# A change to a kernel

A Trainium2 kernel in Tile for eight cores. Each change is traced through the code before it is run; then its result is given, and at the end why.

## The inputs

From the reference program:

~~~python
kernel_name = 'mk_perceiver_d1_seqx_r2_6412f3'
~~~

The reference program's inputs, by name, type and shape, before any split over the cores:

~~~text
x: bfloat16 [1, 512, 1024]
ctx_512: bfloat16 [1, 8192, 256]
L0_xattn_Wq: bfloat16 [1024, 1024]
L0_xattn_Wkv_expand: bfloat16 [2048, 256]
L0_xattn_Wout: bfloat16 [1024, 1024]
L0_attn_w_gate: bfloat16 [5632, 1024]
L0_attn_norm_gate: bfloat16 [1024]
L0_attn_w_down: bfloat16 [1024, 2816]
L0_attn_norm_down: bfloat16 [2816]
L0_ffn_rms_weight: bfloat16 [1024]
L0_ffn_router_w: bfloat16 [1024, 8]
L0_ffn_w_gate: bfloat16 [8, 1024, 512]
L0_ffn_w_up: bfloat16 [8, 1024, 512]
L0_ffn_w_down: bfloat16 [8, 512, 1024]
L0_ffn_sw_gate: bfloat16 [1024, 512]
L0_ffn_sw_up: bfloat16 [1024, 512]
L0_ffn_sw_down: bfloat16 [512, 1024]
~~~

## The kernel

This version passes the check below.

~~~python
from concourse import mybir
import concourse.bass as bass
from concourse.masks import make_identity
BF = mybir.dt.bfloat16
F32 = mybir.dt.float32
I32 = mybir.dt.int32
ALU = mybir.AluOpType
ACT = mybir.ActivationFunctionType
AX = mybir.AxisListType
G = [list(range(8))]
F16 = mybir.dt.float16
MAGIC = 1536.0
ALL = ("core_a", "core_b", "hbm")
CAP = 32
MAN = {mybir.EngineType.PE, mybir.EngineType.DVE, mybir.EngineType.Activation, mybir.EngineType.SP}
def input_shard_spec():
    return {
        "L0_xattn_Wq": (ALL, None),
        "L0_xattn_Wout": (ALL, None),
        "L0_attn_w_down": (None, ALL),
        "L0_attn_norm_down": (ALL,),
    }
def bcast(ap, p):
    return bass.AP(ap.tensor, ap.offset, [[0, p]] + [list(d) for d in ap.ap])
def kernel(tc, ins, outs):
    nc = tc.nc
    pid = nc.sync.partition_id()
    pid_a = nc.scalar.partition_id()
    V, A, T, PL = nc.vector, nc.scalar, nc.tensor, nc.gpsimd
    share = {
        "gn": ("gn", 1), "yb": ("gn", 1),
        "probs": ("R", 1), "yr": ("R", 1),
        "woT": ("W", 1), "xa": ("W", 1),
        "pT": ("J", 1), "zf": ("hn", 1), "maskf": ("z3", 1),
        "xT": ("A", 1), "qx": ("A", 1), "wab": ("WAB", 1), "wdab": ("WAB", 1), "swg": ("WAB", 1),
        "xt": ("xt", 1), "swd": ("xt", 1), "wqc": ("wqc", 1), "z2": ("wqc", 1), "junk": ("junk", 1), "x3": ("junk", 1), "er0": ("A", 1), "er1": ("wqc", 1), "er2": ("wq", 1), "xa0": ("W", 1), "xa1": ("A", 1), "xa2": ("eu", 1), "sd": ("J", 1), "eb0": ("R", 1), "eb1": ("lgu_g", 1), "eb2": ("esgx", 1),
        "fe_g": ("W", 1), "eg": ("eg", 1), "fe_u": ("R", 1), "eu": ("eu", 1), "fe_d": ("gn", 1), "ed": ("ed", 1),
    }
    with tc.sbuf_pool(name="sb", bufs=1) as sb, tc.psum_pool(name="ps", bufs=1) as ps:
        def S(name, shape, dt=BF):
            tag, bufs = share.get(name, (name, 1))
            return sb.tile(shape, dt, name=name, tag=tag, bufs=bufs)
        def SB(name, shape, dt, tag, bufs=2):
            return sb.tile(shape, dt, name=name, tag=tag, bufs=bufs)
        def P(name, shape=None, dt=F32, tag="mm", bufs=5):
            return ps.tile(shape or [128, 512], dt, name=name, tag=tag, bufs=bufs)
        def PT(name, shape):
            return ps.tile(shape, BF, name=name, tag="tp", bufs=2)
        def exch(dst, src, pat, kind, stream=None):
            with tc.collective(replica_groups=G, shared_outs=[dst], sems=1, stream=stream) as cc:
                (r,) = cc.sems
                inc = cc.remote_dma_broadcast_einops(dst, src, remote_sem=r, **{kind: pat})
                cc.wait_inc(r, inc, acquire=[dst])
        def after(inst, dep):
            tc.add_manual_dep(
                inst.ins, dep.ins.name,
                mybir.DependencyInfo(mybir.DependencyClass.Sync, mybir.DependencyReason.DATA),
                reason="hold the load",
            )
        def load(out, in_, dep=None, eng=None):
            i = (eng or nc.sync).dma_start(out=out, in_=in_)
            if dep is not None:
                after(i, dep)
            return i
        lo, hi = slice(0, 64), slice(64, 128)
        halves = (lo, hi)
        region = tc.manual_schedule(engines=MAN)
        region.__enter__()
        zb = S("zb", [128, 512])
        V.memset(zb[:], 0.0)
        def warm(n):
            p = P("warm")
            for _ in range(n):
                T.matmul(p[:], lhsT=zb[:, :128], rhs=zb[:], start=True, stop=True)
        wq = S("wq", [128, 1024])
        load(wq[:], ins["L0_xattn_Wq"][:, :])
        xs = S("xs", [128, 512])
        for h in range(2):
            load(xs[halves[h], :], ins["x"][0][bass.ds(pid_a * 64, 64), 512 * h : 512 * h + 512], eng=nc.scalar)
        dum = S("dum", [1, 1], F32)
        A.activation(dum[:], zb[:1, :1], ACT.Exp)
        ctx = S("ctx", [128, 4, 256])
        load(ctx[:], ins["ctx_512"][0, 0:512, :].rearrange("(a p) f -> p a f", p=128))
        xt = S("xt", [128, 4, 1024])
        ngb = S("ngb", [128, 512])
        load(xt[:, 3, :], ins["x"][0][384:512, :])
        wkv = S("wkv", [128, 2, 256])
        load(wkv[:], ins["L0_xattn_Wkv_expand"].rearrange("(j r) f -> r j f", j=2)[bass.ds(pid * 128, 128), :, :])
        for i in (2, 1, 0):
            load(xt[:, i, :], ins["x"][0][128 * i : 128 * i + 128, :])
        wo = S("wo", [128, 1024])
        load(wo[:], ins["L0_xattn_Wout"][:, :])
        gn = S("gn", [128, 6, 1024])
        wg_in = ins["L0_attn_w_gate"]
        def load_gn(h, part, dep=None):
            r0 = pid * 352 + 2816 * h
            if part == 0:
                load(gn[:, 3 * h : 3 * h + 2, :], wg_in[bass.ds(r0, 256), :].rearrange("(a p) f -> p a f", p=128), dep)
            else:
                load(gn[:96, 3 * h + 2, :], wg_in[bass.ds(r0 + 256, 96), :], dep)
        identf = S("identf", [128, 128], F32)
        make_identity(nc, identf[:])
        ident = S("ident", [128, 128])
        V.tensor_copy(ident[:], identf[:])
        c192 = S("c192", [128, 1], F32)
        PL.memset(c192[:], 192.0)
        ident16 = S("ident16", [128, 128], F16)
        PL.tensor_copy(ident16[:], identf[:])
        mhalf = S("mhalf", [128, 4], F32)
        PL.memset(mhalf[:], -0.5)
        phalf = S("phalf", [128, 4], F32)
        PL.memset(phalf[:], 0.5)
        def power(name, in_ap, n, e):
            o = S(name, [128, n], F32)
            PL.tensor_tensor(out=o[:], in0=in_ap, in1=e[:, :n], op=ALU.pow)
            return o
        def lnstats(name, src):
            st = S(name + "_st", [128, 12], F32)
            V.bn_stats(st[:, 0:6], src)
            V.tensor_copy(st[lo, 6:12], st[hi, 0:6])
            V.tensor_copy(st[hi, 6:12], st[lo, 0:6])
            mv = S(name + "_mv", [128, 2], F32)
            V.bn_aggr(mv[:], st[:])
            return mv
        def transpose_halves(name, src):
            pt = PT(name + "_p", [128, 4, 2, 64])
            for kk in range(4):
                T.transpose(pt[:, kk].rearrange("p h i -> p (h i)"), src[:, 128 * kk : 128 * kk + 128], ident[:])
            o = S(name, [128, 8, 64])
            V.tensor_copy(o[:].rearrange("p (h kk) i -> p kk h i", h=2), pt[:])
            return o
        zf = S("zf", [128, 128], F32)
        PL.memset(zf[:], 0.0)
        maskf = S("maskf", [128, 128], F32)
        PL.affine_select(out=maskf[:], in_=zf[:], pattern=[[-1, 128]], compare_op=ALU.is_ge, fill=-1e30, base=0, channel_multiplier=1)
        mask = S("mask", [128, 128])
        PL.tensor_copy(mask[:], maskf[:])
        onesf = S("onesf", [128, 128], F32)
        PL.memset(onesf[:], 1.0)
        ones = S("ones", [128, 128])
        PL.memset(ones[:], 1.0)
        trif = S("trif", [64, 64], F32)
        PL.affine_select(out=trif[:], in_=onesf[:64, :64], pattern=[[1, 64]], compare_op=ALU.is_gt, fill=0.0, base=0, channel_multiplier=-1)
        tri = S("tri", [64, 64])
        iota = S("iota", [128, CAP], F32)
        PL.iota(iota[:], pattern=[[1, CAP]], base=-1000, channel_multiplier=0, allow_small_or_imprecise_dtypes=True)
        sel = S("sel", [128, 4, 64])
        rsx = S("rsx", [64, 8, 1], F32)
        rsq = S("rsq", [128, 4, 1], F32)
        ln1_st = S("ln1_st", [128, 12], F32)
        mv1 = S("mv1", [128, 2], F32)
        v1 = S("v1", [128, 1], F32)
        warm(7)
        junk = S("junk", [128, 512])
        wqm = S("wqm", [128, 1], F32)
        V.tensor_reduce(out=wqm[:], in_=wq[:], axis=AX.X, op=ALU.add)
        wqc = S("wqc", [128, 1024])
        got_q = V.tensor_scalar(wqc[:], wq[:], 1024.0, wqm[:], op0=ALU.mult, op1=ALU.subtract)
        for h in range(2):
            load(ngb[halves[h], :], bcast(ins["L0_attn_norm_gate"][512 * h : 512 * h + 512], 64), got_q)
        def evac2(dst, pt, n):
            i = V.tensor_copy(dst[:, : n // 2], pt[:, : n // 2])
            A.copy(dst[:, n // 2 :], pt[:, n // 2 :])
            return i
        U16 = mybir.dt.uint16
        ctxT = S("ctxT", [128, 2, 512])
        wqT = S("wqT", [128, 8, 128])
        wkvT = S("wkvT", [128, 2, 2, 128])
        xT = S("xT", [128, 4, 8, 128])
        qT = S("qT", [128, 512])
        kT = S("kT", [128, 512])
        vv = S("vv", [128, 4, 128])
        probs = S("probs", [128, 2, 4, 512])
        nmx = S("nmx", [128, 8], F32)
        nmb = S("nmb", [128, 8], F32)
        ssum = S("ssum", [128, 8], F32)
        rsum = S("rsum", [128, 8], F32)
        dia = S("dia", [128, 8, 128])
        pT = S("pT", [128, 2, 4, 512])
        wab = S("wab", [128, 6, 1024])
        po = P("po", tag="acc", bufs=1)
        po0 = None
        pabs = P("pabs")
        st = {}
        def tr_ctx():
            pt = PT("ctxT_p", [128, 2, 512])
            for k in range(2):
                for a in range(4):
                    T.transpose(pt[:, k, 128 * a : 128 * a + 128], ctx[:, a, 128 * k : 128 * k + 128], ident[:])
            evac2(ctxT, pt, 2)
        marks = []
        def tr_rows(name, dst, src, full=False):
            pt = PT(name, [128, 8, 128])
            for k in range(8):
                T.transpose(pt[:, k, :], src[:, 128 * k : 128 * k + 128], ident[:])
            if full:
                V.tensor_copy(dst, pt[:])
            else:
                marks.append(evac2(dst, pt, 8))
        def tr_wkv():
            pt = PT("wkvT_p", [128, 2, 2, 128])
            for k in range(2):
                for j in range(2):
                    T.transpose(pt[:, k, j, :], wkv[:, j, 128 * k : 128 * k + 128], ident[:])
            V.tensor_copy(wkvT[:], pt[:])
        def tr_x(i):
            tr_rows(f"xT_p{i}", xT[:, i], xt[:, i, :], full=(i <= 1))
        def q_pe(i):
            st["q", i] = P(f"pq{i}", [128, 128])
            for k in range(8):
                T.matmul(st["q", i][:], lhsT=wqT[:, k, :], rhs=xT[:, i, k, :], start=(k == 0), stop=(k == 7))
        def q_ev(i):
            pq = st["q", i]
            return V.tensor_copy(qT[:, 128 * i : 128 * i + 128], pq[:])
        def s_pe(i):
            n = 128 * (i + 1)
            for h in range(2):
                hp = halves[h]
                p_s = P(f"s{h}{i}") if i > 0 or h > 0 else P(f"s{h}{i}", [128, 128], tag="tp", bufs=2)
                T.matmul(p_s[:, :n], lhsT=qT[hp, 128 * i : n], rhs=kT[hp, 0:n], start=True, stop=False)
                T.matmul(p_s[:, n - 128 : n], lhsT=ident[:], rhs=mask[:], start=False, stop=True)
                st["s", i, h] = p_s
        def mx(i):
            n = 128 * (i + 1)
            for h in range(2):
                c = 2 * i + h
                V.tensor_reduce(out=nmx[:, c : c + 1], in_=st["s", i, h][:, :n], axis=AX.X, op=ALU.max, negate=True)
            if i == 3:
                V.tensor_copy(rsq[lo], rsx[:, 0::2])
                V.tensor_copy(rsq[hi], rsx[:, 1::2])
            V.tensor_scalar_mul(nmb[:, 2 * i : 2 * i + 2], nmx[:, 2 * i : 2 * i + 2], rsq[:, i, :])
        def ex(i):
            n = 128 * (i + 1)
            for h in range(2):
                c = 2 * i + h
                A.activation(probs[:, h, i, :n], st["s", i, h][:, :n], ACT.Exp, bias=nmb[:, c : c + 1], scale=rsq[:, i, :], accum_out=ssum[:, c : c + 1])
        def rc(i):
            V.reciprocal(rsum[:, 2 * i : 2 * i + 2], ssum[:, 2 * i : 2 * i + 2])
            for h in range(2):
                c = 2 * i + h
                (PL if i > 2 else V).tensor_scalar(dia[:, c, :], ident[:], rsum[:, c : c + 1], None, op0=ALU.mult)
        def tp_pe(i):
            for h in range(2):
                c = 2 * i + h
                if h == 0 or i > 1:
                    bank = P(f"pt{h}{i}")
                p_t = bank if i > 1 else bank[:, 256 * h : 256 * h + 256]
                for j in range(i + 1):
                    T.matmul(p_t[:, 128 * j : 128 * j + 128], lhsT=probs[:, h, i, 128 * j : 128 * j + 128], rhs=dia[:, c, :], start=True, stop=True)
                st["t", i, h] = p_t
        def ev_p(i):
            n = 128 * (i + 1)
            if i > 0:
                A.copy(pT[:, 0, i, :n], st["t", i, 0][:, :n])
            else:
                V.tensor_copy(pT[:, 0, i, :n], st["t", i, 0][:, :n])
            A.copy(pT[:, 1, i, :n], st["t", i, 1][:, :n])
        def p_v(i):
            nonlocal po0
            if i == 0:
                po0 = P("po0", [128, 128], tag="tp", bufs=2)
            for j in range(i + 1):
                for h in range(2):
                    o = po[halves[h], 128 * i : 128 * i + 128] if i > 0 else po0[halves[h], :]
                    T.matmul(o, lhsT=vv[:, j, 64 * h : 64 * h + 64], rhs=pT[:, h, i, 128 * j : 128 * j + 128], start=(j == 0), stop=(j == i))
        def abs_and(i):
            p = 96 if i % 3 == 2 else 128
            V.tensor_scalar(wab[:p, i, :].bitcast(U16), gn[:p, i, :].bitcast(U16), 0x7FFF, None, op0=ALU.bitwise_and)
        def abs_pe(i):
            p = 96 if i % 3 == 2 else 128
            for c in range(2):
                T.matmul(pabs[:], lhsT=ones[:p, :], rhs=wab[:p, i, 512 * c : 512 * c + 512], start=(i == 0 and c == 0), stop=False)
        tr_ctx()
        V.bn_stats(ln1_st[:, 0:6], xs[:])
        tr_rows("wqT_p", wqT, wqc)
        V.tensor_copy(ln1_st[lo, 6:12], ln1_st[hi, 0:6])
        V.tensor_copy(ln1_st[hi, 6:12], ln1_st[lo, 0:6])
        tr_x(3)
        V.bn_aggr(mv1[:], ln1_st[:])
        V.tensor_scalar(v1[:], mv1[:, 1:2], 1e-5, 64.0 * 2.0**20, op0=ALU.add, op1=ALU.mult)
        rs1 = power("rs1", v1[:], 1, mhalf)
        exch(rsx[:], rs1[:64], "R p f -> S p R f", "repeat")
        tr_wkv()
        for h in range(2):
            for part in range(2):
                if h + part == 0:
                    load_gn(h, part, marks[1])
        q_pe(3)
        q_ev(3)
        pk = P("pk")
        for k in range(2):
            T.matmul(pk[:], lhsT=wkvT[:, k, 0, :], rhs=ctxT[:, k, :], start=(k == 0), stop=(k == 1))
        A.copy(kT[:], pk[:])
        tr_x(2)
        for h in range(2):
            for part in range(2):
                if h + part > 0:
                    load_gn(h, part, marks[2])
        s_pe(3)
        mx(3)
        for j in (2, 5):
            PL.memset(gn[96:128, j, :], 0.0)
        woT_l = S("woT_l", [128, 8, 128])
        pt = PT("woT_p", [128, 8, 128])
        for k in range(8):
            T.transpose(pt[:, k, :], wo[:, 128 * k : 128 * k + 128], ident[:])
        A.copy(woT_l[:], pt[:])
        woT = S("woT", [128, 8, 8, 128])
        exch(woT[:], woT_l[:], "R p k o -> S p R k o", "repeat")
        ex(3)
        q_pe(2)
        q_ev(2)
        tr_x(1)
        s_pe(2)
        mx(2)
        pv = P("pv", [128, 4, 128])
        for a in range(4):
            for k in range(2):
                T.matmul(pv[:, a, :], lhsT=ctxT[:, k, 128 * a : 128 * a + 128], rhs=wkvT[:, k, 1, :], start=(k == 0), stop=(k == 1))
        A.copy(vv[:], pv[:])
        ex(2)
        q_pe(1)
        hold = q_ev(1)
        wdn = S("wdn", [128, 8, 352])
        wdab = S("wdab", [128, 8, 352])
        load(wdn[:], ins["L0_attn_w_down"].rearrange("(a p) f -> p a f", p=128), hold)
        ndb = S("ndb", [128, 352])
        load(ndb[:], bcast(ins["L0_attn_norm_down"][:], 128), hold)
        rwb = S("rwb", [128, 512])
        for h in range(2):
            load(rwb[halves[h], :], bcast(ins["L0_ffn_rms_weight"][512 * h : 512 * h + 512], 64), hold)
        rtw = S("rtw", [128, 8, 8])
        load(rtw[:], ins["L0_ffn_router_w"].rearrange("(a p) e -> p a e", p=128), hold)
        rc(3)
        tr_x(0)
        s_pe(1)
        mx(1)
        tp_pe(3)
        q_pe(0)
        q_ev(0)
        ev_p(3)
        ex(1)
        rc(2)
        s_pe(0)
        mx(0)
        ex(0)
        tp_pe(2)
        rc(1)
        ev_p(2)
        p_v(3)
        tp_pe(1)
        rc(0)
        ev_p(1)
        tp_pe(0)
        abs_and(0)
        ev_p(0)
        p_v(2)
        p_v(1)
        at = S("at", [128, 8, 64])
        V.tensor_copy(at[:, 2:8], po[:, 128:512].rearrange("p (s t) -> p s t", s=6))
        p_v(0)
        V.tensor_copy(at[:, 0:2], po0[:].rearrange("p (s t) -> p s t", s=2))
        aT = S("aT", [128, 8, 64])
        exch(aT[:], at[:], "R p S t -> S p R t", "rearrange", stream="a")
        wacc = S("wacc", [128, 2], F32)
        for i in range(3, 5):
            A.activation(wab[:, i, :], gn[:, i, :], ACT.Abs, accum_out=wacc[:, i - 3 : i - 2])
        for i in (1, 2, 5):
            abs_and(i)
        for i in (0, 1, 2, 5):
            abs_pe(i)
        T.matmul(pabs[:, 0:2], lhsT=onesf[:], rhs=wacc[:], start=False, stop=True)
        region.__exit__(None, None, None)
        region = tc.manual_schedule(engines=MAN | {mybir.EngineType.Pool})
        region.__enter__()
        wst = S("wst", [128, 1], F32)
        A.activation(junk[:, :512], pabs[:], ACT.Copy, accum_out=wst[:])
        wsta = S("wsta", [128, 8], F32)
        exch(wsta[:], wst[:], "R p f -> S p (R f)", "repeat")
        A.activation(dum[:], zb[:1, :1], ACT.Silu)
        def wmean(name, allsum, n):
            s = S(name + "_s", [128, 1], F32)
            V.tensor_reduce(out=s[:], in_=allsum, axis=AX.X, op=ALU.add)
            m = S(name + "_m", [128, 3], F32)
            V.tensor_scalar(m[:, 0:1], s[:], 1.0 / n, 1e-5, op0=ALU.mult, op1=ALU.max)
            V.reciprocal(m[:, 1:2], m[:, 0:1])
            V.tensor_scalar_mul(m[:, 2:3], m[:, 0:1], -1.0)
            return m
        def tern_clip(w, m):
            return V.tensor_scalar(w, w, m[:, 2:3], m[:, 0:1], op0=ALU.max, op1=ALU.min)
        def tern_round(w, m):
            return V.tensor_scalar(w, w, m[:, 1:2], 192.0, op0=ALU.mult, op1=ALU.add)
        V.scalar_tensor_tensor(out=tri[:], in0=identf[:64, :64], scalar=-1000.0, in1=trif[:], op0=ALU.mult, op1=ALU.add)
        mod16 = S("mod16", [128, 16], F32)
        V.tensor_reduce(out=mod16[:], in_=identf[:].rearrange("q (r p) -> q p r", p=16), axis=AX.X, op=ALU.add)
        mine8 = S("mine8", [128, 8], F32)
        V.tensor_reduce(out=mine8[:], in_=identf[:].rearrange("q (r p) -> q r p", p=16), axis=AX.X, op=ALU.add)
        div4 = S("div4", [64, 16], F32)
        V.tensor_reduce(out=div4[:], in_=identf[:64, :64].rearrange("q (j t) -> q j t", t=4), axis=AX.X, op=ALU.add)
        mod4 = S("mod4", [64, 4], F32)
        V.tensor_reduce(out=mod4[:], in_=identf[:64, :64].rearrange("q (j t) -> q t j", t=4), axis=AX.X, op=ALU.add)
        rep4 = S("rep4", [64, 128], F32)
        PL.tensor_copy(rep4[:].rearrange("i (r j) -> i r j", r=8), div4[:].unsqueeze(1).to_broadcast([64, 8, 16]))
        PL.memset(sel[:], 0.0)
        for t in range(4):
            PL.tensor_copy(sel[:, t, t::4], mod16[:])
        gnA, gnB = gn[:, :, 0:512], gn[:, :, 512:1024]
        x2 = S("x2", [128, 512], F32)
        py = P("py", tag="acc", bufs=1)
        T.matmul(py[:], lhsT=ident[:], rhs=xs[:], start=True, stop=False)
        for k in range(8):
            for h in range(2):
                mm = T.matmul(py[halves[h], :], lhsT=aT[:, k, :], rhs=woT[:, 4 * h : 4 * h + 4, k, :], start=False, stop=(k == 7))
                if k + h == 0:
                    got_aT = mm
        eg = S("eg", [128, 8, 512])
        load(eg[:], ins["L0_ffn_w_gate"][bass.ds(pid, 1)].rearrange("o (a p) f -> p (o a) f", p=128), got_aT)
        eu = S("eu", [128, 8, 512])
        load(eu[:], ins["L0_ffn_w_up"][bass.ds(pid, 1)].rearrange("o (a p) f -> p (o a) f", p=128), got_aT)
        ed = S("ed", [128, 4, 1024])
        edv = ins["L0_ffn_w_down"][bass.ds(pid, 1)].rearrange("o (a p) f -> p (o a) f", p=128)
        ql = S("ql", [128, 9, 64])
        qlf = ql[:, 8, 0:16].bitcast(F32)
        wsd = S("wsd", [128, 1], F32)
        A.activation(wdab[:], wdn[:], ACT.Abs, accum_out=wsd[:])
        V.memset(ql[:, 8, :], 0.0)
        pwd = P("pwd", [128, 1])
        T.matmul(pwd[:], lhsT=onesf[:], rhs=wsd[:], start=True, stop=True)
        A.copy(qlf[:, 4:5], pwd[:])
        mv2 = lnstats("ln2", py[:])
        v2 = S("v2", [128, 1], F32)
        PL.tensor_scalar(v2[:], mv2[:, 1:2], 1.0 + 1e-8, 1e-13, op0=ALU.mult, op1=ALU.add)
        sq2 = power("sq2", v2[:], 1, phalf)
        fl2 = S("fl2", [128, 1], F32)
        PL.tensor_scalar(fl2[:], sq2[:], 1e-5, 0.0, op0=ALU.mult, op1=ALU.add)
        c2 = power("c2", v2[:], 1, mhalf)
        z2 = S("z2", [128, 512], F32)
        V.scalar_tensor_tensor(out=z2[:], in0=py[:], scalar=mv2[:, 0:1], in1=ngb[:], op0=ALU.subtract, op1=ALU.mult)
        am2 = S("am2", [128, 2], F32)
        V.tensor_reduce(out=am2[:, 0:1], in_=z2[:], axis=AX.X, op=ALU.max, apply_absolute_value=True)
        wg_s = S("wg_s", [128, 1], F32)
        V.tensor_reduce(out=wg_s[:], in_=wsta[:], axis=AX.X, op=ALU.add)
        V.tensor_scalar(am2[lo, 1:2], am2[hi, 0:1], fl2[hi], 1.0 / 127.0, op0=ALU.max, op1=ALU.mult)
        V.tensor_scalar(am2[hi, 1:2], am2[lo, 0:1], fl2[lo], 1.0 / 127.0, op0=ALU.max, op1=ALU.mult)
        wmg = S("wmg", [128, 3], F32)
        V.tensor_scalar(wmg[:, 0:1], wg_s[:], 1.0 / (5632 * 1024), 1e-5, op0=ALU.mult, op1=ALU.max)
        a2 = S("a2", [128, 1], F32)
        V.scalar_tensor_tensor(out=a2[:], in0=am2[:, 0:1], scalar=1.0 / 127.0, in1=am2[:, 1:2], op0=ALU.mult, op1=ALU.max)
        V.reciprocal(wmg[:, 1:2], wmg[:, 0:1])
        for j in range(3, 6):
            A.activation(gn[:, j, 0:512], gn[:, j, 0:512], ACT.Identity, scale=wmg[:, 1:2], bias=c192[:])
        sc2 = S("sc2", [128, 1], F32)
        V.reciprocal(sc2[:], a2[:])
        V.tensor_scalar_mul(wmg[:, 2:3], wmg[:, 0:1], -1.0)
        qn = S("qn", [128, 512], F16)
        V.tensor_scalar(qn[:], z2[:], sc2[:], MAGIC, op0=ALU.mult, op1=ALU.add)
        dq1 = S("dq1", [64, 4], F32)
        V.tensor_scalar(dq1[:], mod4[:], a2[:64], c2[:64], op0=ALU.mult, op1=ALU.mult)
        pqt = ps.tile([128, 4, 2, 64], F16, name="qnT_p", tag="tp", bufs=2)
        for kk in range(4):
            T.transpose(pqt[:, kk].rearrange("p h i -> p (h i)"), qn[:, 128 * kk : 128 * kk + 128], ident16[:])
        pdq = P("pdq", [128, 4])
        T.matmul(pdq[:], lhsT=rep4[:], rhs=dq1[:], start=True, stop=True)
        A.copy(qlf[:, 0:4], pdq[:])
        A.copy(x2[:], py[:])
        mkw = S("mkw", [128, 8], F32)
        V.tensor_scalar_add(ql[:, 0:8, :].rearrange("p (h kk) i -> p kk h i", h=2), pqt[:], -MAGIC)
        qx = S("qx", [128, 9, 8, 64])
        qxf = qx[:, 8, :, 0:16].bitcast(F32)
        exch(qx[:].bitcast(F32), ql[:].bitcast(F32), "R p k t -> S p k R t", "repeat")
        warm(8)
        got_b = tern_round(gn[:, 0:3, 0:512], wmg)
        V.tensor_scalar(gnA, gnA, 191.0, 193.0, op0=ALU.max, op1=ALU.min)
        tern_clip(gnB, wmg)
        load(ed[:], edv, got_b)
        swg = S("swg", [128, 8, 512])
        load(swg[:], ins["L0_ffn_sw_gate"].rearrange("(a p) f -> p a f", p=128), got_b)
        swu = S("swu", [128, 8, 512])
        load(swu[:], ins["L0_ffn_sw_up"].rearrange("(a p) f -> p a f", p=128), got_b)
        V.tensor_scalar_mul(mkw[:], mine8[:], wmg[:, 0:1])
        tern_round(gnB, wmg)
        gT = S("gT", [128, 8, 2, 352])
        def gate_T(k):
            pt = PT(f"gT_p{k}", [128, 2, 352]) if k % 2 == 0 else P(f"gT_p{k}", [128, 2, 352], BF)
            for h in range(2):
                for j in range(3):
                    n = 128 if j < 2 else 96
                    T.transpose(pt[:, h, 128 * j : 128 * j + n], gn[:n, 3 * h + j, 128 * k : 128 * k + 128], ident[:n, :n])
            if k in (2, 4, 6):
                V.tensor_scalar_add(gT[:, k, :, :], pt[:], -192.0)
            else:
                A.activation(gT[:, k, :, :], pt[:], ACT.Copy, bias=-192.0)
        for k in range(8):
            gate_T(k)
        dqm = S("dqm", [128, 4, 8], F32)
        V.tensor_tensor(out=dqm[:], in0=qxf[:, :, 0:4].rearrange("p r t -> p t r"), in1=mkw[:].unsqueeze(1).to_broadcast([128, 4, 8]), op=ALU.mult)
        dqa = S("dqa", [128, 4], F32)
        V.tensor_reduce(out=dqa[:], in_=dqm[:], axis=AX.X, op=ALU.add)
        wmd = wmean("wmd", qxf[:, :, 4], 2816 * 1024)
        tern_clip(wdn[:], wmd)
        tern_round(wdn[:], wmd)
        hw = S("hw", [128, 4, 352], F32)
        fst = S("fst", [128, 4, 2], F32)
        fsa = S("fsa", [128, 4, 8, 2], F32)
        s3 = S("s3", [128, 4], F32)
        dq3 = S("dq3", [128, 4], F32)
        hqT = S("hqT", [128, 4, 3, 128])
        hq = S("hq", [128, 4, 352], F16)
        yb = S("yb", [128, 4, 1024])
        yr = S("yr", [128, 4, 1024])
        marks.clear()
        dT = S("dT", [128, 3, 1024])
        def down_T(j):
            n = 128 if j < 2 else 96
            pt = P(f"dT_p{j}", [128, 1024], BF)
            for a in range(8):
                T.transpose(pt[:n, 128 * a : 128 * a + 128], wdn[:, a, 128 * j : 128 * j + n], ident[:])
            A.activation(dT[:n, j, :], pt[:n, :], ACT.Copy, bias=-192.0)
        def ffn1(t):
            pg = P(f"pg{t}", [128, 352])
            pu = P(f"pu{t}", [128, 352])
            for k in range(8):
                l = qx[:, k, :, :].rearrange("p r t -> p (r t)")[:, t::4]
                mm = T.matmul(pg[:], lhsT=l, rhs=gT[:, k, 0, :], start=(k == 0), stop=(k == 7))
                if k == 0:
                    marks.append(mm)
                T.matmul(pu[:], lhsT=l, rhs=gT[:, k, 1, :], start=(k == 0), stop=(k == 7))
            return pg, pu
        def post1_a(t, pg, pu):
            sg = SB(f"sg{t}", [128, 352], F32, "sg")
            A.activation(sg[:], pg[:], ACT.Silu, scale=dqa[:, t : t + 1])
            hh = SB(f"hh{t}", [128, 352], F32, "hh")
            V.scalar_tensor_tensor(out=hh[:], in0=pu[:], scalar=dqa[:, t : t + 1], in1=sg[:], op0=ALU.mult, op1=ALU.mult)
            st["hh", t] = hh
        def post1_b(t):
            hh = st["hh", t]
            jk = SB(f"jk{t}", [128, 352], BF, "jk")
            A.activation(jk[:], hh[:], ACT.Square, accum_out=fst[:, t, 0:1])
            V.tensor_mul(hw[:, t, :], hh[:], ndb[:])
            V.tensor_reduce(out=fst[:, t, 1:2], in_=hw[:, t, :], axis=AX.X, op=ALU.max, apply_absolute_value=True)
        def post1(t, pg, pu):
            post1_a(t, pg, pu)
            post1_b(t)
        def send_stats(t0, t1):
            exch(fsa[:, t0:t1], fst[:, t0:t1], "R p t f -> S p t R f", "repeat")
        def stats_a(t0, t1):
            n = t1 - t0
            ssq = S(f"ssq{t0}", [128, n], F32)
            V.tensor_reduce(out=ssq[:], in_=fsa[:, t0:t1, :, 0], axis=AX.X, op=ALU.add)
            v3 = S(f"v3{t0}", [128, n], F32)
            V.tensor_scalar(v3[:], ssq[:], 1.0 / 2816, 1e-8, op0=ALU.mult, op1=ALU.add)
            st["r3", t0] = power(f"r3{t0}", v3[:], n, mhalf)
            st["v3", t0] = v3
            amx = S(f"amx{t0}", [128, n], F32)
            V.tensor_reduce(out=amx[:], in_=fsa[:, t0:t1, :, 1], axis=AX.X, op=ALU.max)
            st["amx", t0] = amx
        def stats_b(t0, t1):
            n = t1 - t0
            v3, r3, amx = st["v3", t0], st["r3", t0], st["amx", t0]
            sq3 = S(f"sq3{t0}", [128, n], F32)
            V.scalar_tensor_tensor(out=sq3[:], in0=v3[:], scalar=1e-5 / 127.0, in1=r3[:], op0=ALU.mult, op1=ALU.mult)
            a3 = S(f"a3{t0}", [128, n], F32)
            V.scalar_tensor_tensor(out=a3[:], in0=amx[:], scalar=1.0 / 127.0, in1=sq3[:], op0=ALU.mult, op1=ALU.max)
            V.reciprocal(s3[:, t0:t1], a3[:])
            V.scalar_tensor_tensor(out=dq3[:, t0:t1], in0=a3[:], scalar=wmd[:, 0:1], in1=r3[:], op0=ALU.mult, op1=ALU.mult)
        def quant(t):
            return V.tensor_scalar(hq[:, t, :], hw[:, t, :], s3[:, t : t + 1], MAGIC, op0=ALU.mult, op1=ALU.add)
        def tr_h(t):
            pt = ps.tile([128, 3, 128], F16, name=f"hq_p{t}", tag="tp", bufs=2)
            for j in range(3):
                n = 128 if j < 2 else 96
                T.transpose(pt[:n, j, :], hq[:, t, 128 * j : 128 * j + n], ident16[:])
            st["h", t] = pt
        def ev_h(t, on_act=False):
            pt = st["h", t]
            if on_act:
                A.activation(hqT[:, t, 0:2, :], pt[:, 0:2, :], ACT.Copy, bias=-MAGIC)
            else:
                V.tensor_scalar_add(hqT[:, t, 0:2, :], pt[:, 0:2, :], -MAGIC)
            A.activation(hqT[:96, t, 2, :], pt[:96, 2, :], ACT.Copy, bias=-MAGIC)
        def ffn2_pe(t, *hfs):
            for hf in hfs or range(2):
                pd = P(f"pd{t}{hf}")
                for j in range(3):
                    n = 128 if j < 2 else 96
                    T.matmul(pd[:], lhsT=hqT[:n, t, j, :], rhs=dT[:n, j, 512 * hf : 512 * hf + 512], start=(j == 0), stop=(j == 2))
                st["d", t, hf] = pd
        def ffn2_ev(t):
            A.mul(yb[:, t, 0:512], st["d", t, 0][:], dq3[:, t : t + 1])
            if t < 2:
                A.mul(yb[:, t, 512:1024], st["d", t, 1][:], dq3[:, t : t + 1])
            else:
                V.tensor_scalar_mul(yb[:, t, 512:1024], st["d", t, 1][:], dq3[:, t : t + 1])
        def send_y(cc, t0, t1):
            r = cc.sems[t0 // 2]
            inc = cc.remote_dma_broadcast_einops(yr[:, t0:t1], yb[:, t0:t1], remote_sem=r, rearrange="R (S p) t f -> S (R p) t f")
            cc.wait_inc(r, inc, acquire=[yr[:, t0:t1]])
        p0 = ffn1(0)
        post1(0, *p0)
        p1 = ffn1(1)
        post1(1, *p1)
        send_stats(0, 2)
        down_T(0)
        p2 = ffn1(2)
        post1(2, *p2)
        down_T(1)
        p3 = ffn1(3)
        send_stats(2, 3)
        stats_a(0, 2)
        stats_b(0, 2)
        quant(0)
        quant(1)
        post1_a(3, *p3)
        down_T(2)
        pz = P("pz", tag="acc", bufs=1)
        T.matmul(pz[:], lhsT=identf[:], rhs=x2[:], start=True, stop=False)
        tr_h(0)
        tr_h(1)
        ev_h(0, True)
        post1_b(3)
        stats_a(2, 3)
        send_stats(3, 4)
        ev_h(1)
        ffn2_pe(0)
        stats_b(2, 3)
        quant(2)
        ffn2_ev(0)
        tr_h(2)
        ffn2_pe(1)
        stats_a(3, 4)
        ev_h(2)
        ffn2_ev(1)
        stats_b(3, 4)
        quant(3)
        ffn2_pe(2, 0)
        tr_h(3)
        ev_h(3)
        ffn2_pe(2, 1)
        with tc.collective(replica_groups=G, shared_outs=[yr[:, 0:2], yr[:, 2:4]], sems=2) as cc:
            send_y(cc, 0, 2)
            ffn2_ev(2)
            ffn2_pe(3)
            ffn2_ev(3)
            send_y(cc, 2, 4)
        for t in range(2):
            for h in range(2):
                T.matmul(pz[halves[h], :], lhsT=sel[:, t, :], rhs=yr[:, t, 512 * h : 512 * h + 512], start=False, stop=False)
        warm(5)
        x3 = S("x3", [128, 512], F32)
        for t in range(2, 4):
            for h in range(2):
                T.matmul(pz[halves[h], :], lhsT=sel[:, t, :], rhs=yr[:, t, 512 * h : 512 * h + 512], start=False, stop=(t == 3))
        warm(5)
        mv3 = lnstats("ln3", pz[:])
        v4 = S("v4", [128, 1], F32)
        PL.tensor_scalar(v4[:], mv3[:, 1:2], 1.0 + 1e-6, 1e-11, op0=ALU.mult, op1=ALU.add)
        c3 = power("c3", v4[:], 1, mhalf)
        z3 = S("z3", [128, 512])
        V.scalar_tensor_tensor(out=z3[:], in0=pz[:], scalar=mv3[:, 0:1], in1=rwb[:], op0=ALU.subtract, op1=ALU.mult)
        got_x3 = A.copy(x3[:], pz[:])
        swd = S("swd", [128, 4, 1024])
        load(swd[:], ins["L0_ffn_sw_down"].rearrange("(a p) f -> p a f", p=128), got_x3)
        hT = transpose_halves("hT", z3)
        hn = S("hn", [128, 512])
        V.tensor_scalar_mul(hn[:], z3[:], c3[:])
        plg = P("plg", [128, 8], tag="tp", bufs=2)
        for k in range(8):
            for h in range(2):
                T.matmul(plg[halves[h], :], lhsT=hT[:, k, :], rhs=rtw[:, k, :], start=(k == 0), stop=(k == 7))
        warm(1)
        l8 = S("l8", [128, 8], F32)
        V.max(l8[:], plg[:])
        mk = S("mk", [128, 8])
        V.tensor_scalar(mk[:], plg[:], l8[:, 1:2], None, op0=ALU.is_ge)
        rk = P("rk", [128, 8], tag="tp", bufs=2)
        for h in range(2):
            T.matmul(rk[halves[h], :], lhsT=tri[:], rhs=mk[:64, :], start=True, stop=True)
        warm(2)
        pm_ = S("pmat", [128, 8, CAP])
        V.tensor_tensor(
            out=pm_[:],
            in0=iota[:].unsqueeze(1).to_broadcast([128, 8, CAP]),
            in1=rk[:].unsqueeze(2).to_broadcast([128, 8, CAP]),
            op=ALU.is_equal,
        )
        ovs = S("ovs", [64, 8], F32)
        V.scalar_tensor_tensor(out=ovs[:], in0=rk[:64], scalar=CAP - 1000.5, in1=mk[:64], op0=ALU.is_gt, op1=ALU.mult)
        ovc = S("ovc", [64, 1], F32)
        V.tensor_reduce(out=ovc[:], in_=ovs[:], axis=AX.X, op=ALU.max)
        sd = S("sd", [128, 8, 8, CAP])
        for kp in range(4):
            pdsp = P(f"pdsp{kp}", [128, 2, 8, CAP])
            for kk in range(2):
                k = 2 * kp + kk
                h, c = k // 4, k % 4
                T.matmul(pdsp[:, kk], lhsT=hn[halves[h], 128 * c : 128 * c + 128], rhs=pm_[halves[h], :, :], start=True, stop=True)
            o = sd[:, :, 2 * kp : 2 * kp + 2, :].rearrange("p e k s -> p k e s")
            if kp % 2 == 0:
                V.tensor_copy(o, pdsp[:])
            else:
                A.copy(o, pdsp[:])
        pov = P("pov", [1, 1])
        T.matmul(pov[:], lhsT=ovc[:], rhs=onesf[:64, 0:1], start=True, stop=True)
        ovi = S("ovi", [1, 1], I32)
        V.tensor_copy(ovi[:], pov[:])
        rd = S("rd", [128, 8, 8, CAP])
        exch(rd[:], sd[:], "R p S k s -> S p R k s", "rearrange")
        def gu_pe(name, wg, wu):
            p = P(name)
            for k in range(8):
                T.matmul(p[lo, :], lhsT=hT[:, k, :], rhs=wg[:, k, :], start=(k == 0), stop=(k == 7))
                T.matmul(p[hi, :], lhsT=hT[:, k, :], rhs=wu[:, k, :], start=(k == 0), stop=(k == 7))
            return p
        def gu_act(name, p):
            g = SB(name + "g", [64, 512], F32, "lgu_g", 1)
            A.activation(g[:], p[lo, :], ACT.Silu, scale=c3[:64])
            hh = SB(name + "h", [64, 512], BF, "lgu_h" if name == "psh" else "hn", 1)
            V.scalar_tensor_tensor(out=hh[:], in0=p[hi, :], scalar=c3[64:128], in1=g[:], op0=ALU.mult, op1=ALU.mult)
            return hh
        def down_tr(name, hh):
            pt = PT(name + "_p", [128, 4, 64])
            for f in range(4):
                T.transpose(pt[:, f, :], hh[:, 128 * f : 128 * f + 128], ident[:64, :64])
            hhT = SB(name + "T", [128, 4, 64], BF, name + "T", 1)
            V.tensor_copy(hhT[:], pt[:])
            return hhT
        psh = gu_pe("psh", swg, swu)
        dl = S("dl", [128, 1], F32)
        V.tensor_scalar(dl[:], l8[:, 0:1], l8[:, 1:2], c3[:], op0=ALU.subtract, op1=ALU.mult)
        th = S("th", [128, 1], F32)
        A.activation(th[:], dl[:], ACT.Tanh, scale=0.5)
        w1 = S("w1", [128, 1], F32)
        V.tensor_scalar(w1[:], th[:], 0.5, 0.5, op0=ALU.mult, op1=ALU.add)
        w2 = S("w2", [128, 1], F32)
        V.tensor_scalar(w2[:], th[:], -0.5, 0.5, op0=ALU.mult, op1=ALU.add)
        wa = S("wa", [128, 8], F32)
        V.tensor_scalar(wa[:], plg[:], l8[:, 0:1], w1[:], op0=ALU.is_equal, op1=ALU.mult)
        wb = S("wb", [128, 8], F32)
        V.tensor_scalar(wb[:], plg[:], l8[:, 1:2], w2[:], op0=ALU.is_equal, op1=ALU.mult)
        V.tensor_add(wa[:], wa[:], wb[:])
        pw = S("pw", [64, 8, CAP])
        V.tensor_tensor(out=pw[:], in0=pm_[:64], in1=wa[:64].unsqueeze(2).to_broadcast([64, 8, CAP]), op=ALU.mult)
        wov = S("wov", [128, 8], F32)
        V.scalar_tensor_tensor(out=wov[:], in0=rk[:], scalar=CAP - 1000.5, in1=wa[:], op0=ALU.is_gt, op1=ALU.mult)
        shh = gu_act("psh", psh)
        n_over = nc.values_load(ovi[:1, :1], min_val=0, max_val=64)
        with tc.If(n_over > 0, name="over"):
            with tc.For_i(0, 8, name="over_e") as e:
                feg = S("fe_g", [128, 8, 512])
                load(feg[:], ins["L0_ffn_w_gate"][bass.ds(e, 1)].rearrange("o (a p) f -> p (o a) f", p=128))
                feu = S("fe_u", [128, 8, 512])
                load(feu[:], ins["L0_ffn_w_up"][bass.ds(e, 1)].rearrange("o (a p) f -> p (o a) f", p=128))
                fed = S("fe_d", [128, 4, 1024])
                load(fed[:], ins["L0_ffn_w_down"][bass.ds(e, 1)].rearrange("o (a p) f -> p (o a) f", p=128))
                fh = gu_act("fgu", gu_pe("fgu", feg, feu))
                fhT = down_tr("fdn", fh)
                pf = P("fdn")
                for f in range(4):
                    for h in range(2):
                        T.matmul(pf[halves[h], :], lhsT=fhT[:, f, :], rhs=fed[:, f, 512 * h : 512 * h + 512], start=(f == 0), stop=(f == 3))
                wcol = S("wcol", [128, 1], F32)
                V.tensor_copy(wcol[:], wov[:, bass.ds(e, 1)])
                V.scalar_tensor_tensor(out=x3[:], in0=pf[:], scalar=wcol[:], in1=x3[:], op0=ALU.mult, op1=ALU.add)
        he = S("he", [128, 4, 8 * CAP])
        for f in range(4):
            pe_ = P(f"pe{f}", [128, 2, 8 * CAP])
            for k in range(8):
                T.matmul(pe_[:, 0, :], lhsT=eg[:, k, 128 * f : 128 * f + 128], rhs=rd[:, :, k, :], start=(k == 0), stop=(k == 7))
            for k in range(8):
                T.matmul(pe_[:, 1, :], lhsT=eu[:, k, 128 * f : 128 * f + 128], rhs=rd[:, :, k, :], start=(k == 0), stop=(k == 7))
            sg = SB(f"esg{f}", [128, 8 * CAP], BF, "esg")
            A.activation(sg[:], pe_[:, 0, :], ACT.Silu)
            V.tensor_mul(he[:, f, :], pe_[:, 1, :], sg[:])
            if f == 1:
                ptw = PT("ptw", [128, 2, 64])
                for a in range(2):
                    T.transpose(ptw[:, a, :], pw[:].rearrange("p e s -> p (e s)")[:, a::2], ident[:64, :64])
                pwT = S("pwT", [128, 2, 64])
                V.tensor_copy(pwT[:], ptw[:])
                shhT = down_tr("psd", shh)
        pieces = ((0, 512), (512, 256), (768, 256))
        eb = [S(f"eb{i}", [128, 2, n]) for i, (_, n) in enumerate(pieces)]
        er = [S(f"er{i}", [128, 2, n]) for i, (_, n) in enumerate(pieces)]
        pc = [P("pc0", tag="acc", bufs=1), P("pc1"), P("pc2")]
        def where(i):
            c, n = pieces[i]
            return halves[c // 512], slice(c % 512, c % 512 + n)
        def sh_down(i):
            hp, cs = where(i)
            c, n = pieces[i]
            for f in range(4):
                T.matmul(pc[i][hp, :n], lhsT=shhT[:, f, :], rhs=swd[:, f, c : c + n], start=(f == 0), stop=False)
        sh_down(0)
        with tc.collective(replica_groups=G, shared_outs=[e[:] for e in er], sems=3) as cc:
            for i, (c, n) in enumerate(pieces):
                for a in range(2):
                    pd = P(f"md{a}{i}")
                    for f in range(4):
                        T.matmul(pd[:, :n], lhsT=he[:, f, a::2], rhs=ed[:, f, c : c + n], start=(f == 0), stop=(f == 3))
                    if a == 0:
                        A.copy(eb[i][:, a, :], pd[:, :n])
                    else:
                        V.tensor_copy(eb[i][:, a, :], pd[:, :n])
                r = cc.sems[i]
                inc = cc.remote_dma_broadcast_einops(er[i][:], eb[i][:], remote_sem=r, rearrange="R (S p) a d -> S (R p) a d")
                cc.wait_inc(r, inc, acquire=[er[i][:]])
        sh_down(1)
        sh_down(2)
        xo = [S(f"xo{i}", [64, n]) for i, (_, n) in enumerate(pieces)]
        xa = [S(f"xa{i}", [64, 8, n]) for i, (_, n) in enumerate(pieces)]
        with tc.collective(replica_groups=G, shared_outs=[x[:] for x in xa], sems=3) as cc:
            for i, (c, n) in enumerate(pieces):
                hp, cs = where(i)
                for a in range(2):
                    T.matmul(pc[i][hp, :n], lhsT=pwT[:, a, :], rhs=er[i][:, a, :], start=False, stop=(a == 1))
                V.tensor_add(xo[i][:], pc[i][hp, :n], x3[hp, cs])
                r = cc.sems[i]
                inc = cc.remote_dma_broadcast_einops(xa[i][:], xo[i][:], remote_sem=r, repeat="R p f -> S p R f")
                cc.wait_inc(r, inc, acquire=[xa[i][:]])
        for i, (c, n) in enumerate(pieces):
            load(outs[0][0][:, c : c + n].rearrange("(r p) f -> p r f", p=64), xa[i][:], eng=nc.scalar if i == 1 else nc.sync)
        region.__exit__(None, None, None)
~~~

## The check

Each version is built for the chip and then run in the instruction-level simulator with its race detector on. The run must end, and the outputs must be finite and agree with the reference within bounds. A version can fail by a data race, a semaphore race, a deadlock, NaN or inf, wrong values, a read of memory that it has not written, or a refusal by the build. The simulator fills memory that was never written with NaN and refuses most reads of bytes that still belong to an earlier tile. Tile gives a tile its slot at its first write; tiles of one tag take their slots in the order in which the code first writes them, while other ready work may be reordered; a deadlock over slots is found when the kernel is built.

## Change 1, to the kernel above

~~~diff
--- before.py
+++ after.py
@@ -1,5 +1,6 @@
 from concourse import mybir
 import concourse.bass as bass
+from concourse.libnrt import PhysicalAddress, get_dma_mask_from_physical, logical_to_physical_core_id
 from concourse.masks import make_identity
 BF = mybir.dt.bfloat16
 F32 = mybir.dt.float32
@@ -30,10 +31,10 @@
     share = {
         "gn": ("gn", 1), "yb": ("gn", 1),
         "probs": ("R", 1), "yr": ("R", 1),
-        "woT": ("W", 1), "xa": ("W", 1),
+        "woT": ("W", 1), "xaw": ("W", 1),
         "pT": ("J", 1), "zf": ("hn", 1), "maskf": ("z3", 1),
         "xT": ("A", 1), "qx": ("A", 1), "wab": ("WAB", 1), "wdab": ("WAB", 1), "swg": ("WAB", 1),
-        "xt": ("xt", 1), "swd": ("xt", 1), "wqc": ("wqc", 1), "z2": ("wqc", 1), "junk": ("junk", 1), "x3": ("junk", 1), "er0": ("A", 1), "er1": ("wqc", 1), "er2": ("wq", 1), "xa0": ("W", 1), "xa1": ("A", 1), "xa2": ("eu", 1), "sd": ("J", 1), "eb0": ("R", 1), "eb1": ("lgu_g", 1), "eb2": ("esgx", 1),
+        "xt": ("xt", 1), "swd": ("xt", 1), "wqc": ("wqc", 1), "z2": ("wqc", 1), "junk": ("junk", 1), "x3": ("junk", 1), "er0": ("A", 1), "er1": ("wqc", 1), "er2": ("wq", 1), "sd": ("J", 1), "eb0": ("R", 1), "eb1": ("lgu_g", 1), "eb2": ("esgx", 1),
         "fe_g": ("W", 1), "eg": ("eg", 1), "fe_u": ("R", 1), "eu": ("eu", 1), "fe_d": ("gn", 1), "ed": ("ed", 1),
     }
     with tc.sbuf_pool(name="sb", bufs=1) as sb, tc.psum_pool(name="ps", bufs=1) as ps:
@@ -761,6 +762,8 @@
                 wcol = S("wcol", [128, 1], F32)
                 V.tensor_copy(wcol[:], wov[:, bass.ds(e, 1)])
                 V.scalar_tensor_tensor(out=x3[:], in0=pf[:], scalar=wcol[:], in1=x3[:], op0=ALU.mult, op1=ALU.add)
+        xaw = S("xaw", [64, 8192])
+        PL.memset(xaw[:].bitcast(F32), 0.0)
         he = S("he", [128, 4, 8 * CAP])
         for f in range(4):
             pe_ = P(f"pe{f}", [128, 2, 8 * CAP])
@@ -779,6 +782,7 @@
                 V.tensor_copy(pwT[:], ptw[:])
                 shhT = down_tr("psd", shh)
         pieces = ((0, 512), (512, 256), (768, 256))
+        xa = [xaw[:, 8 * c : 8 * c + 8 * n].rearrange("p (r f) -> p r f", r=8) for c, n in pieces]
         eb = [S(f"eb{i}", [128, 2, n]) for i, (_, n) in enumerate(pieces)]
         er = [S(f"er{i}", [128, 2, n]) for i, (_, n) in enumerate(pieces)]
         pc = [P("pc0", tag="acc", bufs=1), P("pc1"), P("pc2")]
@@ -807,16 +811,26 @@
         sh_down(1)
         sh_down(2)
         xo = [S(f"xo{i}", [64, n]) for i, (_, n) in enumerate(pieces)]
-        xa = [S(f"xa{i}", [64, 8, n]) for i, (_, n) in enumerate(pieces)]
-        with tc.collective(replica_groups=G, shared_outs=[x[:] for x in xa], sems=3) as cc:
+        with tc.collective(replica_groups=G, shared_outs=[xaw[:]], sems=3) as cc:
             for i, (c, n) in enumerate(pieces):
                 hp, cs = where(i)
                 for a in range(2):
                     T.matmul(pc[i][hp, :n], lhsT=pwT[:, a, :], rhs=er[i][:, a, :], start=False, stop=(a == 1))
                 V.tensor_add(xo[i][:], pc[i][hp, :n], x3[hp, cs])
-                r = cc.sems[i]
-                inc = cc.remote_dma_broadcast_einops(xa[i][:], xo[i][:], remote_sem=r, repeat="R p f -> S p R f")
-                cc.wait_inc(r, inc, acquire=[xa[i][:]])
+            for arm in tc.SwitchCoreId([mybir.EngineType.Pool], n=128):
+                rank = arm.logical % 8
+                first = arm.logical - rank
+                phys = [logical_to_physical_core_id(first + r, arm.node_id_4) for r in range(8)]
+                masks = [get_dma_mask_from_physical(p, phys[0]) for p in phys]
+                to = PhysicalAddress.from_phys(phys[0], node_id=arm.node_id_4)
+                for i in range(len(pieces)):
+                    cc.remote_dma(
+                        xa[i][:, rank, :], xo[i][:], remote_sem=cc.sems[i],
+                        pid=to.pnc, routing_id=to.rid, dma_engine_mask=masks[rank],
+                    )
+                if rank == 0:
+                    for i in range(len(pieces)):
+                        cc.wait_inc(cc.sems[i], sum(m.bit_count() for m in masks), acquire=[xa[i]])
         for i, (c, n) in enumerate(pieces):
-            load(outs[0][0][:, c : c + n].rearrange("(r p) f -> p r f", p=64), xa[i][:], eng=nc.scalar if i == 1 else nc.sync)
+            load(outs[0][0][:, c : c + n].rearrange("(r p) f -> p r f", p=64), xa[i], eng=nc.scalar if i == 1 else nc.sync)
         region.__exit__(None, None, None)
~~~

### Trace

1. The diff, hunk by hunk.
   - An import adds `PhysicalAddress`, `get_dma_mask_from_physical` and `logical_to_physical_core_id`.
   - `share` swaps `xa` for `xaw` on tag "W" and drops `xa0` (W), `xa1` (A) and `xa2` (eu).
   - After the `If` block, `xaw` of shape [64, 8192] is created and zeroed on Pool through an F32 view.
   - `xa` becomes three views of `xaw`, defined after `pieces`.
   - The last collective names one shared output, `xaw[:]`. Its broadcast becomes a per-core switch on Pool that sends only to `phys[0]`; the wait is inside `if rank == 0`.
   - The final `load` reads `xa[i]` as a view.

2. Shapes of the views. Piece 0 has c=0, n=512 and gives columns 0:4096. Piece 1 has c=512, n=256 and gives 4096:6144. Piece 2 has c=768, n=256 and gives 6144:8192. With r=8 the shapes are [64,8,512], [64,8,256] and [64,8,256]. The pieces tile the row without overlap, and 8192 columns are filled exactly. `xa[i][:, rank, :]` is [64, n], and `xo[i]` is [64, n] bf16. The shapes agree, and the partition dimension stays first. Closed.

3. Space and tag order. `woT` is 8·8·128·2 = 16384 bytes per partition, and `xaw` is 8192·2 = 16384 bytes. Tag "W" therefore keeps its maximum. Its first writes come in the order `woT`, then `fe_g` in the conditional loop, then `xaw` by the memset that follows the block. Does the memset hit live bytes? The last reads of `woT` are the `py` matmuls, long before; those of `fe_g` are matmuls inside the loop. The slot release covers both, and nothing before those readers depends on `xaw`, so no slot cycle forms. Tags "A" and "eu" only lose a tenant.

4. The memset operand. `PL.memset(xaw[:].bitcast(F32), 0.0)` covers 4096 fp32 words in SBUF on 64 partitions. The GpSimd page of the Trainium skill lists memset among its operations and bars only PSUM; this tile is in SBUF. All 8192 bf16 values become zero, so every byte the final loads read has a writer on every core.

5. Can a peer's write land in rank 0's `xaw` before rank 0's memset, which would then erase data? The send is inside `tc.collective(replica_groups=G, shared_outs=[xaw[:]], sems=3)`. The declared shared output is the whole tile, the collective has ready signals that peers wait for, and the memset precedes the collective on that same tile. This is the order used for the other exchanges, now with a local writer ahead of the ready signal: a write-after-write on a tracked tile. The declaration of the whole of `xaw` closes it.

6. The senders. On core 0, rank=0 and first=0; on core 3, rank=3 and first=0; on core 7, rank=7 and first=0. Arms for higher ids compute other groups of eight, and eight cores do not take them. Each core builds the same list `phys` and the same `masks`, and targets `phys[0]`. Core r writes slice r of each piece: core 0 writes columns 0:512 of piece 0, core 3 writes 1536:2048, core 7 writes 3584:4096. The slices are disjoint, so no two senders meet.

7. The semaphores. Piece i uses `cc.sems[i]`, one semaphore per piece, so increments of one piece cannot satisfy another's wait. Sender r uses `masks[r]`; rank 0 waits for `sum(m.bit_count() for m in masks)`, over all eight masks. Can the wait pass early? The DMA page of the Trainium skill says that several transfers sharing a semaphore are safely landed only at the full count. The wait asks for the full total of eight senders, so partial counts from some of them cannot meet it. That a sender posts one increment per mask bit is implied by the code's sum; the builder's own lines are not printed. No printed line contradicts it.

8. Waits missing on ranks 1 to 7. The old code waited on all cores. Now those cores receive nothing: all three transfers go to `phys[0]`, so their semaphores stay untouched and no wait is owed. No hang follows there. On rank 0 all eight cores, itself included, send all three pieces, so every wait can be met.

9. Sources. `xo[i]` is written by `V.tensor_add` before the switch, for all three i. Pool's sends follow under tracked dependencies, and `xo` is not rewritten later. The sends are traced after the third piece's addition. The matmuls into `pc[i]` and the reads of `x3` are unchanged. Does Pool, in the manual schedule, wait on something behind it? Before the switch it has the memset and earlier statistics work; the additions on VectorE depend on neither. Closed.

10. The final loads. On rank 0 `acquire=[xa[i]]` names exactly the view that `load` reads, for each of three pieces, so SP and ACT read after the acquiring wait. With `(r p) f -> p r f`, row 64·r+p takes slot r, and core r holds tokens 64·r onward, as `xs` was loaded from `pid_a * 64`. Slot order equals rank order, so rank 0's output is complete and correctly placed.

11. Outputs on ranks 1 to 7. Their `xaw` holds only zeros, and their `load` stores zeros in their own output. Is that a wrong value? It is, if the check compares each core's copy; it is not, if the result is taken from the first core. The harness lines that choose are not printed. The zero fill gives those stores defined, finite data, so neither NaN nor an unwritten read arises.

12. Weighing. No certain fault was found. The riskiest new access is the remote write into rank 0's zeroed `xaw`, closed by `shared_outs=[xaw[:]]` before it and the full-count `wait_inc` after it. The remaining doubts are the zero output on ranks 1 to 7, which would show as wrong values, and the undisplayed rule for increments per mask bit. The forecast is a pass, with wrong values as the chief alternative.

Verdict before the run: it passes the check (chance of passing: 64 in 100).

### Result

The version passed the check.

## Why change 1 passed

A near version read memory that it had not written, or went out of bounds:

~~~text
concourse.bass_interp.WorkerFailure: Worker process crashed during simulation: 2 (exit code 1), 3 (exit code 1), 4 (exit code 1), 5 (exit code 1), 6 (exit code 1), 7 (exit code 1), 8 (exit code 1)
Worker 2 raised RuntimeError: Attempt to read data for sbuf tensor xa1_1364 (id: 192) accessed memory that's potentially conflicting with
- qx_610 (line 43, id: 93)
- er0_1298 (line 43, id: 185)
~~~

From that version to this one:

~~~diff
--- before.py
+++ after.py
@@ -32,8 +32,8 @@
         "gn": ("gn", 1), "yb": ("gn", 1),
         "probs": ("R", 1), "yr": ("R", 1),
-        "woT": ("W", 1), "xa": ("W", 1),
+        "woT": ("W", 1), "xaw": ("W", 1),
         "pT": ("J", 1), "zf": ("hn", 1), "maskf": ("z3", 1),
         "xT": ("A", 1), "qx": ("A", 1), "wab": ("WAB", 1), "wdab": ("WAB", 1), "swg": ("WAB", 1),
-        "xt": ("xt", 1), "swd": ("xt", 1), "wqc": ("wqc", 1), "z2": ("wqc", 1), "junk": ("junk", 1), "x3": ("junk", 1), "er0": ("A", 1), "er1": ("wqc", 1), "er2": ("wq", 1), "xa0": ("W", 1), "xa1": ("A", 1), "xa2": ("eu", 1), "sd": ("J", 1), "eb0": ("R", 1), "eb1": ("lgu_g", 1), "eb2": ("esgx", 1),
+        "xt": ("xt", 1), "swd": ("xt", 1), "wqc": ("wqc", 1), "z2": ("wqc", 1), "junk": ("junk", 1), "x3": ("junk", 1), "er0": ("A", 1), "er1": ("wqc", 1), "er2": ("wq", 1), "sd": ("J", 1), "eb0": ("R", 1), "eb1": ("lgu_g", 1), "eb2": ("esgx", 1),
         "fe_g": ("W", 1), "eg": ("eg", 1), "fe_u": ("R", 1), "eu": ("eu", 1), "fe_d": ("gn", 1), "ed": ("ed", 1),
     }
@@ -763,4 +763,6 @@
                 V.tensor_copy(wcol[:], wov[:, bass.ds(e, 1)])
                 V.scalar_tensor_tensor(out=x3[:], in0=pf[:], scalar=wcol[:], in1=x3[:], op0=ALU.mult, op1=ALU.add)
+        xaw = S("xaw", [64, 8192])
+        PL.memset(xaw[:].bitcast(F32), 0.0)
         he = S("he", [128, 4, 8 * CAP])
         for f in range(4):
@@ -781,4 +783,5 @@
                 shhT = down_tr("psd", shh)
         pieces = ((0, 512), (512, 256), (768, 256))
+        xa = [xaw[:, 8 * c : 8 * c + 8 * n].rearrange("p (r f) -> p r f", r=8) for c, n in pieces]
         eb = [S(f"eb{i}", [128, 2, n]) for i, (_, n) in enumerate(pieces)]
         er = [S(f"er{i}", [128, 2, n]) for i, (_, n) in enumerate(pieces)]
@@ -809,6 +812,5 @@
         sh_down(2)
         xo = [S(f"xo{i}", [64, n]) for i, (_, n) in enumerate(pieces)]
-        xa = [S(f"xa{i}", [64, 8, n]) for i, (_, n) in enumerate(pieces)]
-        with tc.collective(replica_groups=G, shared_outs=[x[:] for x in xa], sems=3) as cc:
+        with tc.collective(replica_groups=G, shared_outs=[xaw[:]], sems=3) as cc:
             for i, (c, n) in enumerate(pieces):
                 hp, cs = where(i)
@@ -829,6 +831,6 @@
                 if rank == 0:
                     for i in range(len(pieces)):
-                        cc.wait_inc(cc.sems[i], sum(m.bit_count() for m in masks), acquire=[xa[i][:]])
+                        cc.wait_inc(cc.sems[i], sum(m.bit_count() for m in masks), acquire=[xa[i]])
         for i, (c, n) in enumerate(pieces):
-            load(outs[0][0][:, c : c + n].rearrange("(r p) f -> p r f", p=64), xa[i][:], eng=nc.scalar if i == 1 else nc.sync)
+            load(outs[0][0][:, c : c + n].rearrange("(r p) f -> p r f", p=64), xa[i], eng=nc.scalar if i == 1 else nc.sync)
         region.__exit__(None, None, None)
~~~

The riskiest place is the final `load` of `xa[i]`, which every core runs although only rank 0 receives data: all three `cc.remote_dma` calls aim at `phys[0]`. On the other cores nothing arrives, so those bytes need a local writer. `PL.memset(xaw[:].bitcast(F32), 0.0)` is that writer: 4096 fp32 words cover all 8192 bf16 columns of the 64 partitions.

The near version lacked it. It made `xa0`, `xa1` and `xa2` on tags W, A and eu, and its wait likewise stood under `if rank == 0`. Workers 2 to 8 crashed; worker 2's message names a read of `xa1` conflicting with `qx` and `er0`, earlier tenants of tag A. Likely the workers are numbered from 1, so that the seven are the non-receiving cores. The rule, that most reads of bytes still belonging to an earlier tile are refused, comes from the check's text and the message.

On rank 0, `shared_outs=[xaw[:]]` takes in the memset, and `acquire=[xa[i]]` holds each load until its piece's full count. Here `wait_inc` itself holds no engine; later accesses of the acquired view wait. The pass shows the checker accepts zeros stored by the other cores.

On a chip. No chip run of this version is shown, and a pass in the simulator leaves that open.

The trace in hindsight. The forecast was right. Step 4 decided it: the memset gives "every byte the final loads read" a writer on every core, and step 11 ties this to the absence of an unwritten read. Two steps give a false reason for a true conclusion. Step 8 says that on ranks 1 to 7 the semaphores stay untouched and no wait is owed. The loads stand after the switch, so on those cores too they wait for the largest count that any arm announces; the join pads the other arms up to that count, and this is why they do not hang. Step 9 says that the additions depend on none of Pool's earlier work. They do depend on it: Pool computes `c3`, which scales `hn`, and through `sd`, `rd`, `he` and `er` it reaches `pc` and `xo`; no cycle forms because that work stands earlier in Pool's order. Steps 7 and 11 left two doubts open on unprinted lines, the increments per mask bit and whose output is compared; the pass settles the first for the simulator and, for the second, shows only that the zeros do no harm there. Step 5 rested on ready signals that no printed line shows.

To carry over. When an exchange to all cores becomes a send to one, check that on every core which receives nothing, each later read of the destination still has a local writer covering all its bytes.
